# A change to a kernel

A Trainium2 kernel in raw Bass. Each change is traced through the code before it is run; then its result is given, and at the end why.

## The inputs

From the reference program:

~~~python
kernel_name = 'mk_xattn_ffn_d2_seqx_r8_c4bdf8'
~~~

The reference program's inputs, by name, type and shape:

~~~text
x: float32 [16, 64, 512]
ctx_4096: float32 [16, 64, 512]
mask_BxSxS2_ff0: float32 [16, 64, 64]
L0_xattn_wq: float32 [512, 4096]
L0_xattn_wk: float32 [512, 1024]
L0_xattn_wv: float32 [512, 1024]
L0_xattn_wo: float32 [4096, 512]
L0_ffn_w_gate: float32 [1376, 512]
L0_ffn_w_up: float32 [1376, 512]
L0_ffn_w_down: float32 [512, 1376]
L1_xattn_Wq: float32 [512, 4096]
L1_xattn_Wk: float32 [512, 1024]
L1_xattn_Wv: float32 [512, 1024]
L1_xattn_Wo: float32 [4096, 512]
L1_xattn_q_norm_w: float32 [128]
L1_xattn_k_norm_w: float32 [128]
L1_ffn_gamma: float32 [512]
L1_ffn_beta: float32 [512]
L1_ffn_w1: float32 [512, 512]
L1_ffn_b1: float32 [512]
L1_ffn_w3: float32 [512, 512]
L1_ffn_b3: float32 [512]
~~~

## The kernel

This version passes the check below. Parts that the changes do not touch are left out, as marked.

~~~python
from contextlib import ExitStack
import concourse.bass as bass
from concourse import mybir
F32 = mybir.dt.float32
F32R = mybir.dt.float32r
BF16 = mybir.dt.bfloat16
I32 = mybir.dt.int32
ACT = mybir.ActivationFunctionType
ALU = mybir.AluOpType
AX = mybir.AxisListType
P = 128
NB, S, DM = 16, 64, 512
TOK = NB * S
NT = TOK // P
KT = DM // P
HD = 128
NQ, NKV = 32, 8
GROUP = NQ // NKV
BANK = 512
HALF = TOK // BANK
# ... lines 21 to 25 left out
ROUND = 1.5 * 2.0 ** 23
QMAX = 127.0
class Count:
    def __init__(self, sem, per=0, credit=0):
        self.sem, self.per, self.credit = sem, per, credit
    def start(self, eng):
        eng.sem_inc(self.sem, self.credit)
    def need(self, eng, it, n):
        assert n + self.credit > 0
        eng.wait_ge(self.sem, it * self.per + (self.credit + n))
class Chain:
    def __init__(self, eng, sem, per=0):
        self.eng, self.sem, self.per, self.n = eng, sem, per, 0
    def step(self, ins, it=0):
        self.n += 1
        ins.then_inc(self.sem, 1)
        self.eng.wait_ge(self.sem, it * self.per + self.n)
class State:
    pass
def split_product(eng, out, terms, first=True, last=True):
# ... lines 46 to 53 left out
def columns(tile, together):
    if tile.shape[2] == TOK:
        return tile[:].rearrange("p k (w b s) -> p k w b s", b=NB, w=1)
    if together:
        return tile[:].rearrange("p k (b w s) -> p k w b s", b=NB, w=2)
    return tile[:].rearrange("p k (w b s) -> p k w b s", b=NB, w=2)
RAW_SLOTS = 4
# ... lines 61 to 66 stand in the diff
class AttentionWeights:
    def __init__(self, st, tag, wq, wk, wv, wo):
        self.raw, self.tag = st.w_raw, tag
        self.landed = [st.sem(f"{tag}_w_landed{i}") for i in range(RAW_SLOTS)]
        self.rounded, self.split = st.sem(f"{tag}_w_rounded"), st.sem(f"{tag}_w_split")
        self.qkv = {C_Q: wq.rearrange("(k p) (g n) -> p g k n", p=P, n=HD),
                    C_K: wk.rearrange("(k p) (g n) -> p g k n", p=P, n=HD),
                    C_V: wv.rearrange("(k p) (g n) -> p g k n", p=P, n=HD)}
        self.wo = wo.rearrange("(g p) n -> p g n", p=HD)
        self.turns = [(0, c) for c in (C_K, C_V, C_Q, C_Q + 1, C_Q + 2, C_Q + 3)]
        for g in range(NKV):
            self.turns += [(g, C_O + i) for i in range(GROUP)]
            if g + 1 < NKV:
                self.turns += [(g + 1, c) for c in (C_Q, C_Q + 1, C_K, C_V, C_Q + 2, C_Q + 3)]
        self.turn_of = {what: n for n, what in enumerate(self.turns)}
    def place(self, nc, scope):
        self.hi, self.lo = (scope.enter_context(nc.sbuf_tensor(f"{self.tag}_w_{n}", [P, CHUNKS, BANK], F32R))
                            for n in ("hi", "lo"))
# ... lines 85 to 97 left out
    def round_chunk(self, eng, n):
        eng.wait_ge(self.landed[n % RAW_SLOTS], 16 * (n // RAW_SLOTS + 1))
        eng.activation(self.hi[:, self.turns[n][1]], self.raw[:, n % RAW_SLOTS], ACT.Copy).then_inc(self.rounded, 1)
    def split_chunk(self, eng, n):
        chunk = self.turns[n][1]
        eng.wait_ge(self.rounded, n + 1)
        eng.tensor_tensor(self.lo[:, chunk], self.raw[:, n % RAW_SLOTS], raw(self.hi[:, chunk]), ALU.subtract)\
           .then_inc(self.split, 1)
# ... lines 106 to 112 left out
def rsqrt(chain, eng, v, y, t, it=0):
# ... lines 114 to 121 left out
def scale_rows(eng, st, chain, stage, h):
    some = slice(4 * h, 4 * h + 4)
    eng.wait_ge(st.stats_done, NT * stage + 4 * h + 4)
    for t in range(4 * h, 4 * h + 4):
        ins = eng.bn_aggr(st.agg[:, t], st.stats[:, t])
    chain.step(ins)
    chain.step(eng.tensor_scalar(st.var[:, some], st.agg[:, some, 1], LN_EPS, None, ALU.add))
    chain.step(rsqrt(chain, eng, st.var[:, some], st.rstd[:, some], st.tmp[:, some]))
# ... lines 130 to 147 stand in the diff
        return tile[:, :, 0, 2 * t:2 * t + 2, :]
    def ctx_src(self, t):
        part = slice(t % 4 * P, (t % 4 + 1) * P)
        return self.ctx_stage[t // 4][:, :, part].rearrange("p k (b s) -> p k b s", b=2)
    def x_src(self, t):
        return self.bank[t][:].rearrange("p (k b s) -> p k b s", k=KT, b=2)
# ... lines 154 to 180 stand in the diff
        eng.wait_ge(self.st.ctx_landed[t // 2], 16 * (self.ctx_round + 1))
        eng.activation(self.ctx_dest(self.hi, t), self.ctx_src(t), ACT.Copy).then_inc(self.ctx_rounded, 1)
    def lower_ctx(self, eng, t):
        eng.wait_ge(self.ctx_rounded, t + 1)
        eng.tensor_tensor(self.ctx_dest(self.lo, t), self.ctx_src(t), raw(self.ctx_dest(self.hi, t)), ALU.subtract)\
           .then_inc(self.ctx_split[t // 2], 1)
class QuantFfn:
# ... lines 188 to 192 left out
    def __init__(self, nc, st, scope, tag, gamma, beta, w1, b1, w3, b3, out):
        def sb(name, shape, dt=F32):
            return scope.enter_context(nc.sbuf_tensor(f"{tag}_{name}", shape, dt))
        def sem(name):
            return st.sem(f"{tag}_{name}")
        self.st = st
        self.flip_of = {what: n for n, what in enumerate(self.FLIPS)}
        self.weights = [w.rearrange("(o p) i -> p o i", p=P) for w in (w1, w3)]
        self.row_sources = {"gamma": gamma, "beta": beta, "b1": b1, "b3": b3}
        self.out_rows = out.rearrange("b s d -> (b s) d").rearrange("(t p) d -> p t d", p=P)
        def on_keys(name, shape, dt=F32):
            return scope.enter_context(nc.sbuf_tensor(f"{tag}_{name}", shape, dt, side="right"))
# ... lines 205 to 223 left out
    def share(self, banks, job_of, room, proj_full, proj_drained):
        self.proj, self.turned = banks
        self.job_of, self.room, self.proj_full, self.proj_drained = job_of, room, proj_full, proj_drained
    def load(self, eng):
        eng.dma_start(self.w_raw[:, 0], self.weights[0]).then_inc(self.w_landed[0], 16)
        for name, row in self.rows.items():
            eng.dma_start(row[:], self.row_sources[name].partition_broadcast(P)).then_inc(self.rows_landed, 16)
        eng.dma_start(self.w_raw[:, 1], self.weights[1]).then_inc(self.w_landed[1], 16)
    def store(self, eng):
# ... lines 233 to 238 left out
        eng.wait_ge(self.out_landed, 16 * NT)
# ... lines 240 to 254 left out
    def turn_weights(self, eng, l):
        eng.wait_ge(self.w_lined, KT * (l + 1))
# ... lines 257 to 263 left out
    def spread_weight_row(self, eng, l):
# ... lines 265 to 270 left out
        last.then_inc(self.proj_full, 1)
    def copy_weights(self, eng, l):
        for k in range(KT):
            flip = self.flip_of["w", l, k]
            eng.wait_ge(self.flipped, flip + 1)
            eng.activation(self.w_t[:, l, k], self.turned[flip % 2][:], ACT.Copy, bias=-ROUND).then_inc(self.copied, 1)
    def copy_weight_row(self, eng, l):
        job = self.job_of["row", l]
        eng.wait_ge(self.proj_full, job + 1)
        eng.tensor_copy(self.w_row[:, l], self.proj[job % 4][:]).then_inc(self.proj_drained, 1)
    def take_stats(self, eng, t):
        eng.bn_stats(self.st.stats[:, t], self.st.x[:, t]).then_inc(self.stats_taken, 1)
# ... lines 283 to 293 left out
    def normalise(self, eng, t):
        eng.wait_ge(self.scaled, t // 4 + 1)
        eng.activation(self.y[:, t], self.st.x[:, t], ACT.Identity, bias=self.shift[:, t:t + 1],
                       scale=self.rstd[:, t:t + 1]).then_inc(self.normed, 1)
    def weigh(self, eng, t):
        if t == 0:
            eng.wait_ge(self.rows_landed, 64)
        eng.wait_ge(self.normed, t + 1)
        eng.tensor_tensor(self.y[:, t], self.y[:, t], self.rows["gamma"][:], ALU.mult).then_inc(self.weighted, 1)
    def shift_rows(self, eng, t):
        eng.wait_ge(self.weighted, t + 1)
        eng.tensor_tensor(self.y[:, t], self.y[:, t], self.rows["beta"][:], ALU.add).then_inc(self.offset, 1)
# ... lines 306 to 327 left out
    def turn(self, eng, n):
        l, t = self.ITEMS[n]
        flip = self.flip_of["x", n]
        eng.wait_ge(self.lined, n + 1)
        need(eng, self.copied, flip - 1)
        for k in range(KT):
            last = eng.transpose(self.turned[flip % 2][:, k * P:(k + 1) * P], self.y[:, t, k * P:(k + 1) * P],
                                 self.st.ident[:])
        last.then_inc(self.flipped, 1)
# ... lines 337 to 343 left out
    def multiply(self, eng, n):
        l, t = self.ITEMS[n]
        job = self.job_of["x", n]
        eng.wait_ge(self.copied, max(self.flip_of["x", n], self.flip_of["w", l, KT - 1]) + 1)
# ... lines 348 to 351 left out
        last.then_inc(self.proj_full, 1)
    def dequant(self, eng, n):
        l, t = self.ITEMS[n]
        job = self.job_of["x", n]
        eng.wait_ge(self.proj_full, job + 1)
        eng.wait_ge(self.proj_drained, self.job_of["row", l] + 1)
        eng.scalar_tensor_tensor(self.y[:, t], self.proj[job % 4][:], self.scale[:, n:n + 1], self.w_row[:, l],
                                 ALU.mult, ALU.mult).then_inc(self.proj_drained, 1)
    def bias(self, eng, n):
        l, t = self.ITEMS[n]
        eng.wait_ge(self.proj_drained, self.job_of["x", n] + 1)
        eng.tensor_tensor(self.y[:, t], self.y[:, t], self.rows["b1"][:], ALU.add).then_inc(self.biased, 1)
# ... lines 364 to 373 left out
def attention(nc, st, tag, rope, weights, source=None, following=None, tail=None):
    KL = S if rope else 2 * S
    KVH = NBH * KL // (2 * P)
    TKH = NBH * KL // BANK
    SJ = TJ = TKH
    UNITS = 4 * NKV
# ... lines 380 to 394 left out
    proj_job, turn_job, att_job, turned_by = {}, {}, {}, {}
    def number(*what):
        proj_job[what] = len(proj_job)
# ... lines 398 to 434 left out
    with ExitStack() as ctx:
        def sb(name, shape, dt=F32):
            return ctx.enter_context(nc.sbuf_tensor(f"{tag}_{name}", shape, dt))
        def sem(name):
            return st.sem(f"{tag}_{name}")
# ... lines 440 to 457 left out
        sco = [ctx.enter_context(nc.psum_tensor(f"{tag}_sco{i}", [P, BANK], F32)) for i in range(2)]
        att = [ctx.enter_context(nc.psum_tensor(f"{tag}_att{i}", [P, BANK], F32)) for i in range(2)]
        proj_full, proj_drained = sem("proj_full"), sem("proj_drained")
        sco_full, sco_drained = sem("sco_full"), sem("sco_drained")
# ... lines 462 to 465 left out
        if rope:
            rotated, shifted, expd, mask_landed = sem("rotated"), sem("shifted"), sem("expd"), sem("mask_landed")
            x_landed = [sem(f"x_landed{t}") for t in range(NT)]
            tables_landed, norm_landed, ident_zero = sem("tables_landed"), sem("norm_landed"), sem("ident_zero")
        else:
            q_squared, bounded, normed_late = sem("q_squared"), sem("bounded"), sem("normed_late")
            k_summed, k_rooted, k_scaled = sem("k_summed"), sem("k_rooted"), sem("k_scaled")
        chained = sem("dve_chained")
# ... lines 474 to 479 stand in the diff
        def heads(ap):
            return ap.rearrange("p (k n) -> p k n", k=KT)
        def o_slice(tile, u, i):
# ... lines 483 to 490 left out
        def att_room(*what):
            before = att_job[what] - 2
            kind = att_kind[before] if before >= 0 else None
            turned = turned_by[kind] + 1 if kind in turned_by else 0
            return turned, (2 * kind[1] + kind[2] + 1 if kind and kind[0] == "out" else 0)
        def room(eng, job):
            need(eng, proj_drained, job - 3)
        if tail:
            tail.share((proj, sco), proj_job, room, proj_full, proj_drained)
# ... lines 500 to 502 left out
        def _(eng):
# ... lines 504 to 515 left out
            if rope:
                for g in range(2):
                    eng.dma_start(mask_sb[64 * g:64 * g + 64], source["mask"].rearrange("b q k -> q b k")).then_inc(mask_landed, 16)
                for i, name in enumerate(("q_norm", "k_norm")):
                    eng.dma_start(norm_w[:, i:i + 1], source[name].rearrange("(p a) -> p a", a=1)).then_inc(norm_landed, 16)
            for n in range(RAW_SLOTS + 2 if rope else RAW_SLOTS, len(weights.turns)):
                weights.load(eng, n)
            if following:
                eng.wait_ge(w_split, len(weights.turns))
                following.load_first(eng)
            if tail:
                eng.wait_ge(proj_full, proj_job["q", UNITS - 1, 1] + 1)
# ... lines 528 to 530 left out
        def _(eng):
            def kv_job(g, h, j):
                job = proj_job["kv", g, h, j]
                eng.wait_ge(w_split, weights.ready(g, C_V))
                if g == 0 and rope:
                    eng.wait_ge(intake.ctx_split[2 * h + j], 2)
                elif g == 0:
                    eng.wait_ge(intake.ctx_split[2 * h + j // 2], j % 2 + 1)
                    eng.wait_ge(intake.x_split, 4 * h + j + 1)
# ... lines 540 to 547 left out
                last.then_inc(proj_full, 1)
            def q_job(u, a):
                g, h, chunk = u // 4, u % 4 // 2, C_Q + 2 * (u % 2) + a
                job = proj_job["q", u, a]
                eng.wait_ge(w_split, weights.ready(g, chunk))
                if rope and g == 0:
                    eng.wait_ge(intake.x_split, 4 * h + 4)
                room(eng, job)
                split_product(eng, proj[job % 4][:], [
                    (heads(w_hi[:, chunk])[:, k], heads(w_lo[:, chunk])[:, k], x_cols(st.kv_hi, k, h), x_cols(st.kv_lo, k, h))
                    for k in range(KT)]).then_inc(proj_full, 1)
            def q_sums(u):
# ... lines 560 to 569 left out
                last.then_inc(proj_full, 1)
            def turn_keys(g, h):
                need(eng, sco_drained, SJ * key_unit(g, h))
                if g == 0 and h == 0:
                    eng.wait_ge(intake.x_split, 4)
# ... lines 575 to 583 left out
            def scores(u):
# ... lines 585 to 587 left out
                else:
                    eng.wait_ge(proj_drained, proj_job["q", u, 1] + 1)
                eng.wait_ge(keys_copied, TKH * (2 * g + h + 1))
                for i in range(SJ):
                    job = u * SJ + i
                    need(eng, sco_drained, job - 1)
# ... lines 594 to 604 left out
            def turn(u):
                flat = probs[:, u % 2].rearrange("p b k -> p (b k)")
                eng.wait_ge(normed, u + 1)
                for i in range(TJ):
                    turned, out = att_room("turn", u, i)
                    if u == 0:
                        eng.wait_ge(intake.x_split, NT)
                    need(eng, turned_copied, turned)
                    need(eng, out_drained, out)
                    if i:
                        eng.wait_ge(normed_late, u + 1)
                    bank = att_bank("turn", u, i)
                    for c in range(4):
                        last = eng.transpose(bank[:, c * P:(c + 1) * P], flat[:, (4 * i + c) * P:(4 * i + c + 1) * P],
                                             st.ident[:])
                    last.then_inc(att_full, 1)
            def weigh(u):
                g, h = u // 4, u % 4 // 2
                room = [att_room("out", u, i) for i in range(2)]
                eng.wait_ge(v_copied, KVH * (2 * g + h + 1))
                if rope:
                    eng.wait_ge(turned_copied, max(turned_by["turn", u, 0] + 1, room[0][0], room[1][0]))
                    need(eng, out_drained, max(room[0][1], room[1][1]))
                    for c in range(4):
                        cols, tile = slice(c * P, (c + 1) * P), NBH // 2 * h + c
                        for i in range(2):
                            rows = slice(S * i, S * i + S)
                            last = eng.matmul(att_bank("out", u, i)[:, cols], v_rows[rows, tile], probs_t[rows, u % 2, cols],
                                              start=True, stop=True)
                            if c == 3:
                                last.then_inc(att_full, 1)
                    return
                for i in range(2):
                    eng.wait_ge(turned_copied, max(turned_by["turn", u, i] + 1, room[i][0]))
                    need(eng, out_drained, room[i][1])
                    for c in range(4):
                        cols = slice(c * P, (c + 1) * P)
                        last = eng.matmul(att_bank("out", u, i)[:, cols], v_rows[:, NBH * h + 4 * i + c], probs_t[:, i, cols],
                                          start=True, stop=True)
                    last.then_inc(att_full, 1)
            def project(g, h, t, p):
                job = proj_job["out", g, h, t]
                eng.wait_ge(w_split, weights.ready(g, C_O + 2 * p + 1))
                eng.wait_ge(out_drained, 2 * (4 * g + 2 * h + p + 1))
                if p == 0:
                    room(eng, job)
                last = split_product(eng, proj[job % 4][:], [
                    (o_hi[:, a, 2 * t:2 * t + 2, :], o_lo[:, a, 2 * t:2 * t + 2, :], w_hi[:, C_O + a], w_lo[:, C_O + a])
                    for a in (2 * p, 2 * p + 1)], first=(p == 0), last=(p == 1))
                if p == 1:
                    last.then_inc(proj_full, 1)
# ... lines 656 to 718 left out
            if not tail:
                fill_rest(work[:3])
                scores(u + 1)
                turn(u)
# ... lines 723 to 736 stand in the diff
            for p in range(2):
                project(g, 0, 2, p)
            turn(u)
            for p in range(2):
                project(g, 0, 3, p)
# ... lines 742 to 746 left out
            eng.wait_ge(sco_drained, SJ * UNITS)
# ... lines 748 to 768 left out
        def _(eng):
# ... lines 770 to 782 left out
            def rope_q(u, i):
# ... lines 784 to 786 left out
                eng.wait_ge(proj_full, job + 1)
# ... lines 788 to 793 left out
            def take_k(g, h, j):
# ... lines 795 to 798 left out
                if j % 2 == 1:
                    i = j // 2
                    eng.tensor_reduce(k_sum[:, 4 * i:4 * i + 4], k_squares[:, i], AX.X, ALU.add).then_inc(k_summed, 1)
# ... lines 802 to 805 left out
            def take_q(u, a):
# ... lines 807 to 810 left out
                if u == 2:
                    eng.wait_ge(intake.ctx_split[3], 2)
                eng.tensor_copy(q_cols[:, u % 4, :, a, :], proj[job % 4][:].rearrange("p (b s) -> p b s", s=S))\
                   .then_inc(proj_drained, 1)
            def q_means(u):
# ... lines 816 to 818 left out
                eng.wait_ge(proj_full, job + 1)
                eng.tensor_scalar(q_mean[:, u % 2], proj[job % 4][:, 0:NBH], 1.0 / HD, RMS_EPS, ALU.mult, ALU.add)\
                   .then_inc(proj_drained, 1)
            def q_refine(u):
                if rope:
                    return
                eng.wait_ge(proj_drained, proj_job["sum", u] + 1)
                chain.step(rsqrt(chain, eng, q_mean[:, u % 2], q_rms[:, u % 2], q_tmp[:, u % 2]))
            def scale_scores(u):
# ... lines 828 to 840 left out
                eng.scalar_tensor_tensor(probs[:, u % 2], bank, SM_SCALE, mask_sb[:, NBH * h:NBH * (h + 1)],
                                         ALU.mult, ALU.add).then_inc(sco_drained, 1)
                eng.wait_ge(sco_drained, u + 1)
# ... lines 844 to 847 left out
            def add_up(u):
                if rope:
                    eng.wait_ge(expd, u + 1)
                    chain.step(eng.tensor_reduce(total[:, u % 2], probs[:, u % 2], AX.X, ALU.add))
                    eng.reciprocal(total[:, u % 2], total[:, u % 2]).then_inc(inverted, 1)
                    return
                eng.wait_ge(sco_drained, SJ * (u + 1))
                eng.reciprocal(total[:, u % 2], total[:, u % 2]).then_inc(inverted, 1)
                eng.wait_ge(inverted, u + 1)
                half = probs[:, u % 2, NBH // 2:]
                eng.tensor_tensor(half, half, total[:, u % 2, NBH // 2:].unsqueeze(2)
                                  .broadcast_to([P, NBH // 2, KL]), ALU.mult).then_inc(normed_late, 1)
            def out_low(u):
                for i in range(2):
                    eng.wait_ge(out_rounded, 2 * u + i + 1)
                    bank = att_bank("out", u, i)[:].rearrange("p (b g s) -> p b g s", g=2, s=S)
                    eng.tensor_tensor(o_slice(o_lo, u, i), bank, raw(o_slice(o_hi, u, i)), ALU.subtract)\
                       .then_inc(out_drained, 1)
            def add_out(g, h, t):
                job, row = proj_job["out", g, h, t], 4 * h + t
                eng.wait_ge(proj_full, job + 1)
                eng.tensor_tensor(st.x[:, row], proj[job % 4][:], st.x[:, row], ALU.add).then_inc(proj_drained, 1)
                if g == NKV - 1:
# ... lines 871 to 877 stand in the diff
                    add_out(*what[1:])
                elif rope:
                    rope_k(*what[1:])
                else:
                    take_k(*what[1:])
            def first_stats(t):
                eng.wait_ge(x_landed[t], 16)
                eng.bn_stats(st.stats[:, t], st.x[:, t]).then_inc(st.stats_done, 1)
# ... lines 886 to 910 left out
            else:
# ... lines 912 to 921 left out
                for t in range(LATE_STATS, NT):
                    eng.bn_stats(st.stats[:, t], st.x[:, t]).then_inc(st.stats_done, 1)
# ... lines 924 to 962 left out
            if not tail:
                eng.wait_ge(norm_landed, 32)
                eng.scalar_tensor_tensor(st.qk_norm[:], norm_w[:, 0:1], SM_SCALE, norm_w[:, 1:2], ALU.mult, ALU.mult)\
                   .then_inc(st.qk_ready, 1)
                add_out(g, 0, 1)
                add_up(u)
# ... lines 969 to 981 stand in the diff
            add_out(g, 0, 1)
            scale_scores(u + 1)
            tail.scale_weights(eng, chain, 0)
            add_up(u + 1)
            out_low(u)
# ... lines 987 to 1012 left out
        def _(eng):
# ... lines 1014 to 1018 left out
            def copy_v(g, h, j):
                job, half, pair = proj_job["kv", g, h, j], 2 * g + h, tile_of(h, j)
                bank = proj[job % 4][:].rearrange("p (b w d) -> p b w d", b=2, w=2)
                eng.wait_ge(proj_full, job + 1)
# ... lines 1023 to 1027 left out
            def square_q(u, a):
# ... lines 1029 to 1031 left out
                eng.wait_ge(proj_full, job + 1)
# ... lines 1033 to 1042 left out
            def exponentials(u):
# ... lines 1044 to 1048 left out
                for b in range(NBH):
# ... lines 1050 to 1054 left out
                    if c == NBH // SJ - 1:
                        ins.then_inc(sco_drained, 1)
            def copy_turned(u):
                for i in range(TJ):
                    slot = u % 2 if rope else i
                    eng.wait_ge(att_full, att_job["turn", u, i] + 1)
                    eng.activation(probs_t[:, slot], att_bank("turn", u, i)[:], ACT.Copy).then_inc(turned_copied, 1)
            def round_out(u):
# ... lines 1063 to 1073 stand in the diff
                                    (st.rope_cos, "rope_cos"), (st.rope_sin, "rope_sin")):
                    eng.dma_start(table[:], source[name]).then_inc(tables_landed, 16)
                round_w(0, C_K, C_V)
                for t in range(4):
# ... lines 1078 to 1137 left out
                    round_w(g, *range(C_O, C_O + GROUP))
            u = UNITS - 2
            exponentials(u)
            copy_turned(u)
# ... lines 1142 to 1149 stand in the diff
            round_out(u + 1)
            tail.copy_weights(eng, 0)
            for t in range(4):
                tail.normalise(eng, t)
# ... lines 1154 to 1171 left out
        def _(eng):
# ... lines 1173 to 1177 left out
            def rotate(*what):
# ... lines 1179 to 1181 left out
                eng.wait_ge(proj_drained, proj_job[what] + 1)
# ... lines 1183 to 1186 left out
                else:
                    u, g = what[1:]
                    if u == 2:
                        eng.wait_ge(intake.ctx_split[3], 2)
                    dst = q_cols[:, u % 4, :, g, :]
                    a, b = (t[:, r % 2].rearrange("p (b s) -> p b s", s=S) for t in (turn_a, turn_b))
                eng.tensor_tensor(dst, a, b, ALU.add).then_inc(rotated, 1)
# ... lines 1194 to 1201 left out
            def normalise(u):
                eng.wait_ge(inverted, u + 1)
                n = NBH if rope else NBH // 2
                eng.tensor_tensor(probs[:, u % 2, 0:n], probs[:, u % 2, 0:n],
                                  total[:, u % 2, 0:n].unsqueeze(2).broadcast_to([P, n, KL]), ALU.mult)\
                   .then_inc(normed, 1)
            if rope:
# ... lines 1209 to 1216 left out
                eng.wait_ge(st.rows_scaled, 1)
# ... lines 1218 to 1228 left out
            else:
# ... lines 1230 to 1232 left out
                eng.wait_ge(st.rows_scaled, 6)
# ... lines 1234 to 1256 left out
                    split_w(g, C_O, C_O + 1)
                rotate("q", u + 2, 1)
                if n == 0:
                    split_w(g, C_O + 2, C_O + 3)
# ... lines 1261 to 1266 stand in the diff
            for t in range(4):
                tail.weigh(eng, t)
                tail.shift_rows(eng, t)
                if t == 1:
# ... lines 1271 to 1291 left out
class FfnWeights:
    def __init__(self, st, tag, w_gate_t, w_up_t, w_down_t):
        self.raw, self.tag = st.w_raw, tag
        self.landed = [Count(st.sem(f"{tag}_landed{i}"), 16) for i in range(3)]
# ... lines 1296 to 1305 stand in the diff
        return self.raw[0:m, 2] if i == 2 else self.raw[:, i].rearrange("p (k n) -> p k n", k=KT)[:, :, 0:m]
    def load(self, eng, i, c, m):
        part = slice(c * P, c * P + m) if isinstance(c, int) else bass.ds(c * P, m)
        src = self.down[part, :] if i == 2 else self.gate_up[i][:, :, part]
        eng.dma_start(self.dest(i, m), src).then_inc(self.landed[i].sem, 16)
# ... lines 1311 to 1314 left out
    def round_chunk(self, eng, i, c, ahead, sub, m):
        self.landed[i].need(eng, c, 16 * (ahead + 1))
        eng.activation(self.part(self.gu_hi, self.down_hi, i, c + ahead, sub, m), self.dest(i, m), ACT.Copy)\
           .then_inc(self.rounded.sem, 1)
    def split_chunk(self, eng, i, c, ahead, sub, m):
        self.rounded.need(eng, c, 3 * ahead + i + 1)
        hi, lo = (self.part(gu, down, i, c + ahead, sub, m)
                  for gu, down in ((self.gu_hi, self.down_hi), (self.gu_lo, self.down_lo)))
        eng.tensor_tensor(lo, self.dest(i, m), raw(hi), ALU.subtract).then_inc(self.split.sem, 1)
# ... lines 1324 to 1327 left out
def int_ffn(nc, st, tag, weights, following):
    QBITS = 128.0
    PAIRS = 2 * HALF
    with ExitStack() as ctx:
        def sb(name, shape, dt=F32):
# ... lines 1333 to 1340 stand in the diff
        split = weights.split
        pair_full = count("pair_full", HALF, 2 * HALF)
        pair_drained = count("pair_drained", HALF, PAIRS)
        gated = count("gated", HALF)
        measured = count("measured", HALF)
        floored = count("floored", HALF)
        signed = count("signed", HALF, HALF)
        clipped = count("clipped", HALF, HALF)
        primed = st.sem(f"{tag}_primed")
        out_full = st.sem(f"{tag}_out_full")
# ... lines 1351 to 1357 stand in the diff
        def out_bank(t):
            return banks[(t + 4) % 8]
        def width(c):
            return P if c < WIDE else REST
        def chunk_passes(eng, body):
            passes = (WIDE - 2) // 2
            body(0, 0, P, P)
            with eng.Fori(0, passes) as it2:
                for sub in (1, 2):
                    body(it2 * 2 + sub, sub % 2, P, P)
# ... lines 1368 to 1376 stand in the diff
                for i in range(3):
                    split.need(eng, c, i + 1)
                    weights.load(eng, i, c + 1, m)
            load_ctx(eng, st, st.spare, 0)
            following.load(eng, 3)
# ... lines 1382 to 1388 left out
        def _(eng):
            def body(c, sub, m, m_next):
# ... lines 1391 to 1397 left out
                for h in range(HALF):
                    pair_full.need(eng, c, h + 1)
                    pair_drained.need(eng, c, h + 1 - HALF)
                    eng.activation(act[:m, h], banks[4 * sub + 2 * h][:m], ACT.Silu, scale=1.0 / QBITS).then_inc(gated.sem, 1)
                    pair_drained.need(eng, c, h + 1)
# ... lines 1403 to 1413 stand in the diff
            for t in range(NT):
                eng.wait_ge(out_full, t + 1)
                if t == 1:
                    signed.need(eng, 0, CF * HALF)
                if t >= 2:
                    eng.wait_ge(out_signed, t - 1)
                eng.activation(mag[:, t % 2], out_bank(t)[:], ACT.Abs, scale=QBITS)
                eng.activation(sign[:, t % 2], out_bank(t)[:], ACT.Sign).then_inc(out_measured, 1)
# ... lines 1422 to 1429 stand in the diff
                if m_next:
                    for i in range(3):
                        weights.split_chunk(eng, i, c, 1, 1 - sub, m_next)
                for h in range(HALF):
                    floored.need(eng, c, h + 1)
                    eng.tensor_tensor(val[:m, h], flo[:m, h], sign[:m, h], ALU.mult).then_inc(signed.sem, 1)
            chunk_passes(eng, body)
        @block.vector
        def _(eng):
            pair_drained.start(eng)
# ... lines 1440 to 1452 stand in the diff
                chain.n = 0
                def multiply(h):
                    gated.need(eng, c, h + 1)
                    clipped.need(eng, c, h + 1 - HALF)
                    eng.tensor_tensor(val[:m, h], banks[4 * sub + 2 * h + 1][:m], act[:m, h], ALU.mult)\
# ... lines 1458 to 1473 left out
            for t in range(NT):
                eng.wait_ge(out_measured, t + 1)
                out_chain.step(floor_steps(out_chain, eng, 0, P, t % 2))
                eng.tensor_tensor(val[:, t % 2], flo[:, t % 2], sign[:, t % 2], ALU.mult).then_inc(out_signed, 1)
                eng.wait_ge(out_signed, t + 1)
                eng.scalar_tensor_tensor(st.x[:, t], val[:, t % 2], QBITS - 1, st.x[:, t], ALU.min, ALU.add).then_inc(out_added, 1)
                if t < LATE_STATS:
                    eng.wait_ge(out_added, t + 1)
                    eng.bn_stats(st.stats[:, t], st.x[:, t]).then_inc(st.stats_done, 1)
                if t == 4:
                    scale_rows(eng, st, rows_chain, 2, 0)
# ... lines 1485 to 1505 stand in the diff
            split.need(eng, 0, 3 * CF)
            for t in range(NT):
                if t % (NT // HALF) == 0:
                    clipped.need(eng, 0, CF * HALF - 1 + t // (NT // HALF))
# ... lines 1510 to 1515 left out
def build(nc, a, out):
    st = State()
    with ExitStack() as ctx:
        st.sem = lambda name: ctx.enter_context(nc.semaphore(name))
        def sb(name, shape, dt=F32):
            return ctx.enter_context(nc.sbuf_tensor(name, shape, dt))
        st.x = sb("x_rows", [P, NT, DM])
        st.ident, st.ones = sb("ident", [P, P]), sb("ones", [P, P])
        st.qk_norm = sb("qk_norm", [P, 1])
        st.stats = sb("stats", [P, NT, 6])
        st.agg = sb("agg", [P, NT, 2])
        st.var, st.rstd, st.tmp, st.shift = (sb(n, [P, NT]) for n in ("var", "rstd", "tmp", "shift"))
        st.w_raw, st.spare = sb("w_raw", [P, RAW_SLOTS, BANK]), sb("spare", [P, 4, BANK])
        st.stats_done, st.rows_scaled = st.sem("stats_done"), st.sem("rows_scaled")
        st.consts, st.qk_ready = st.sem("consts"), st.sem("qk_ready")
        st.ctx_landed = [st.sem(f"ctx_landed{i}") for i in range(4)]
        st.ctx_cols = a["ctx_t"].rearrange("(k p) t -> p k t", p=P)
        def columns_scope(tag, n, side="left"):
            scope = ExitStack()
            st.kv_hi, st.kv_lo = (scope.enter_context(nc.sbuf_tensor(f"{tag}_{part}", [P, KT, n], F32R, side=side))
                                  for part in ("hi", "lo"))
            return scope
# ... lines 1538 to 1552 stand in the diff
            ffn = QuantFfn(nc, st, scope, "ffn1", a["gamma"], a["beta"], a["w1"], a["b1"], a["w3"], a["b3"], out)
            attention(nc, st, "att1", False, second, tail=ffn)
LAYOUT = [
    ("x", "x", False), ("mask", "mask_BxSxS2_ff0", False),
# ... lines 1557 to 1563 left out
def kernel(**inputs):
# ... lines 1565 to 1568 left out
    for name, given, turn in LAYOUT:
# ... lines 1570 to 1576 left out
    arrays["rope_cos_rows"] = np.ascontiguousarray(np.tile(arrays["rope_cos"].T, (2, 1)))
    arrays["rope_sin_rows"] = np.ascontiguousarray(np.tile(np.concatenate([-np.sin(ang), np.sin(ang)]).astype(np.float32).T, (2, 1)))
# ... lines 1579 to 1585 left out
~~~

## The check

Each version is built for the chip and then run in the instruction-level simulator with its race detector on. The run must end, and the outputs must be finite and agree with the reference within bounds. A version can fail by a data race, a semaphore race, a deadlock, NaN or inf, wrong values, a read of memory that it has not written, or a refusal by the build. The simulator fills memory that was never written with NaN and refuses most reads of bytes that still belong to an earlier tile.

## Change 1, to the kernel above

~~~diff
--- before.py
+++ after.py
@@ -61,6 +61,7 @@
 C_K, C_V, C_Q, C_O = 0, 1, 2, 2 + GROUP
 CHUNKS = 2 + 2 * GROUP
 LATE_STATS = 5
+EARLY_STATS = 6
 def need(eng, sem, n):
     if n > 0:
         eng.wait_ge(sem, n)
@@ -130,18 +131,22 @@
     eng.scalar_tensor_tensor(st.shift[:, some], st.agg[:, some, 0], -1.0, st.rstd[:, some], ALU.mult, ALU.mult)\
        .then_inc(st.rows_scaled, 1)
 class Intake:
-    def __init__(self, st, tag, stage, xn, banks, bank_of, together=False, ctx_stage=None, ctx_round=0):
+    def __init__(self, st, tag, stage, xn, banks, bank_of, together=False, ctx_stage=None, ctx_round=0,
+                 dest=None, first=0):
         def sem(name):
             return st.sem(f"{tag}_{name}")
         self.st, self.stage, self.xn, self.ctx_stage, self.ctx_round = st, stage, xn, ctx_stage, ctx_round
         self.bank = [banks[i] for i in bank_of]
-        self.user = [max([s for s in range(t) if bank_of[s] == bank_of[t]], default=-1) for t in range(NT)]
-        self.x_source = 0 if st.kv_hi.shape[2] == TOK else 1
-        self.hi, self.lo = columns(st.kv_hi, together), columns(st.kv_lo, together)
-        self.xn_done = [sem(f"xn_done{h}") for h in range(HALF)]
+        self.first = first
+        self.user = [max([s for s in range(first, t) if bank_of[s] == bank_of[t]], default=first - 1) for t in range(NT)]
+        hi, lo = dest or (st.kv_hi, st.kv_lo)
+        self.x_source = 0 if hi.shape[2] == TOK else 1
+        self.hi, self.lo = columns(hi, together), columns(lo, together)
+        self.xn_done = [sem(f"xn_done{i}") for i in range(NT // 2)]
         self.turned, self.x_rounded, self.x_split = sem("x_turned"), sem("x_rounded"), sem("x_split")
-        self.ctx_rounded = sem("ctx_rounded")
-        self.ctx_split = [sem(f"ctx_split{i}") for i in range(NT // 2)]
+        if ctx_stage:
+            self.ctx_rounded = sem("ctx_rounded")
+            self.ctx_split = [sem(f"ctx_split{i}") for i in range(NT // 2)]
     def x_dest(self, tile, t):
         return tile[:, :, self.x_source, 2 * t:2 * t + 2, :]
     def ctx_dest(self, tile, t):
@@ -154,27 +159,27 @@
     def normalise(self, eng, t):
         st, ring = self.st, len(self.xn)
         eng.wait_ge(st.rows_scaled, HALF * self.stage + t // 4 + 1)
-        need(eng, self.turned, t - ring + 1)
+        need(eng, self.turned, t - ring + 1 - self.first)
         eng.tensor_scalar(self.xn[t % ring], st.x[:, t], st.agg[:, t, 0:1], st.rstd[:, t:t + 1],
-                          ALU.subtract, ALU.mult).then_inc(self.xn_done[t // 4], 1)
+                          ALU.subtract, ALU.mult).then_inc(self.xn_done[t // 2], 1)
     def normalise_late(self, eng, t):
         st, ring = self.st, len(self.xn)
         eng.wait_ge(st.rows_scaled, HALF * self.stage + t // 4 + 1)
-        need(eng, self.turned, t - ring + 1)
+        need(eng, self.turned, t - ring + 1 - self.first)
         eng.activation(self.xn[t % ring], st.x[:, t], ACT.Identity, bias=st.shift[:, t:t + 1], scale=st.rstd[:, t:t + 1])\
-           .then_inc(self.xn_done[t // 4], 1)
+           .then_inc(self.xn_done[t // 2], 1)
     def turn(self, eng, t):
         xn = self.xn[t % len(self.xn)]
-        eng.wait_ge(self.xn_done[t // 4], t % 4 + 1)
-        need(eng, self.x_split, self.user[t] + 1)
+        eng.wait_ge(self.xn_done[t // 2], t % 2 + 1)
+        need(eng, self.x_split, self.user[t] + 1 - self.first)
         for k in range(KT):
             last = eng.transpose(self.bank[t][:, k * P:(k + 1) * P], xn[:, k * P:(k + 1) * P], self.st.ident[:])
         last.then_inc(self.turned, 1)
     def round_x(self, eng, t):
-        eng.wait_ge(self.turned, t + 1)
+        eng.wait_ge(self.turned, t + 1 - self.first)
         eng.activation(self.x_dest(self.hi, t), self.x_src(t), ACT.Copy).then_inc(self.x_rounded, 1)
     def lower_x(self, eng, t):
-        eng.wait_ge(self.x_rounded, t + 1)
+        eng.wait_ge(self.x_rounded, t + 1 - self.first)
         eng.tensor_tensor(self.x_dest(self.lo, t), self.x_src(t), raw(self.x_dest(self.hi, t)), ALU.subtract)\
            .then_inc(self.x_split, 1)
     def round_ctx(self, eng, t):
@@ -474,6 +479,8 @@
         late_stage = q_cols[:, 2:4].rearrange("p u b g s -> p (u b g s)").rearrange("p (k n) -> p k n", k=KT)
         intake = Intake(st, f"{tag}_in", 0 if rope else 2, [probs_t[:, 0], probs_t[:, 1]], att + sco, (0, 1, 2, 3, 0, 1, 0, 1),
                         not rope, [st.spare, late_stage], 0 if rope else 1)
+        if following:
+            early = Intake(st, f"{tag}_early", 1, [st.spare[:, i] for i in range(4)], sco, (0, 1) * 4, dest=following.columns)
         block = ctx.enter_context(nc.Block())
         def x_cols(tile, k, h):
             return columns(tile, not rope)[:, k, 1, NBH * h:NBH * (h + 1), :]
@@ -723,14 +730,21 @@
                 project(g, 0, 3, 0)
                 weigh(u)
                 project(g, 0, 3, 1)
+                turn(u + 1)
                 project(g, 1, 0, 0)
                 project(g, 1, 1, 0)
-                turn(u + 1)
+                weigh(u + 1)
                 project(g, 1, 2, 0)
-                weigh(u + 1)
                 project(g, 1, 3, 0)
-                for t in range(4):
-                    project(g, 1, t, 1)
+                project(g, 1, 0, 1)
+                eng.wait_ge(sco_drained, SJ * UNITS)
+                early.turn(eng, 0)
+                early.turn(eng, 1)
+                project(g, 1, 1, 1)
+                early.turn(eng, 2)
+                early.turn(eng, 3)
+                project(g, 1, 2, 1)
+                project(g, 1, 3, 1)
                 return
             fill_rest(work[:2])
             scores(u + 1)
@@ -871,7 +885,7 @@
                     eng.wait_ge(proj_drained, job + 1)
                     if tail:
                         tail.take_stats(eng, row)
-                    else:
+                    elif row < EARLY_STATS:
                         eng.bn_stats(st.stats[:, row], st.x[:, row]).then_inc(st.stats_done, 1)
             def take(what):
                 if what[0] == "out":
@@ -969,13 +983,19 @@
                 q_refine(u + 1)
                 add_out(g, 0, 2)
                 scale_scores(u + 1)
+                add_up(u + 1)
+                out_low(u)
                 add_out(g, 0, 3)
-                out_low(u)
-                add_up(u + 1)
                 scale_rows(eng, st, chain, 1, 0)
                 out_low(u + 1)
-                for t in range(4):
-                    add_out(g, 1, t)
+                add_out(g, 1, 0)
+                early.lower_x(eng, 0)
+                early.lower_x(eng, 1)
+                add_out(g, 1, 1)
+                early.lower_x(eng, 2)
+                early.lower_x(eng, 3)
+                add_out(g, 1, 2)
+                add_out(g, 1, 3)
                 return
             add_up(u)
             q_refine(u + 1)
@@ -1063,11 +1083,6 @@
                 for i in range(2):
                     eng.wait_ge(att_full, att_job["out", u, i] + 1)
                     bank = att_bank("out", u, i)[:].rearrange("p (b g s) -> p b g s", g=2, s=S)
-                    if i == 0:
-                        g, h = u // 4, u % 4 // 2
-                        done = (g, 0) if h == 1 else (g - 1, 1)
-                        if done[0] >= 0:
-                            eng.wait_ge(proj_full, proj_job["out", *done, 3] + 1)
                     eng.activation(o_slice(o_hi, u, i), bank, ACT.Copy).then_inc(out_rounded, 1)
             if rope:
                 for table, name in ((st.rope_cos_rows, "rope_cos_rows"), (st.rope_sin_rows, "rope_sin_rows"),
@@ -1142,8 +1157,14 @@
             exponentials(u + 1)
             round_out(u)
             if not tail:
+                following.round_chunk(eng, 0, 0, 0, 0, P)
+                following.round_chunk(eng, 1, 0, 0, 0, P)
                 copy_turned(u + 1)
                 round_out(u + 1)
+                for t in range(4):
+                    early.normalise_late(eng, t)
+                for t in range(4):
+                    early.round_x(eng, t)
                 return
             tail.spread_scales(eng, 0)
             copy_turned(u + 1)
@@ -1261,6 +1282,9 @@
             normalise(UNITS - 2)
             if not tail:
                 normalise(UNITS - 1)
+                eng.wait_ge(st.rows_scaled, HALF + 1)
+                following.split_chunk(eng, 0, 0, 0, 0, P)
+                following.split_chunk(eng, 1, 0, 0, 0, P)
                 return
             normalise(UNITS - 1)
             tail.round_weights(eng, 0)
@@ -1296,10 +1320,15 @@
         self.rounded = Count(st.sem(f"{tag}_rounded"), 3)
         self.split = Count(st.sem(f"{tag}_split"), 3, 3)
         self.gate_up = [m.rearrange("(k p) i -> p k i", p=P) for m in (w_gate_t, w_up_t)]
-        self.down = w_down_t
+        self.down, self.down_hi, self.down_lo = w_down_t, None, None
+    def share(self, hi, lo):
+        flat_hi, flat_lo = (t[:].rearrange("p k t -> p (k t)") for t in (hi, lo))
+        n = KT * TOK
+        self.columns = [flat_hi[:, i * n:(i + 1) * n].rearrange("p (k t) -> p k t", k=KT) for i in range(2)]
+        n = 4 * KT * P
+        self.gu_hi, self.gu_lo = (flat_lo[:, i * n:(i + 1) * n].rearrange("p (a b k n) -> p a b k n", a=2, b=2, k=KT)
+                                  for i in range(2))
     def place(self, nc, scope):
-        self.gu_hi, self.gu_lo = (scope.enter_context(nc.sbuf_tensor(f"{self.tag}_gu_{n}", [P, 2, 2, KT, P], F32R))
-                                  for n in ("hi", "lo"))
         self.down_hi, self.down_lo = (scope.enter_context(nc.sbuf_tensor(f"{self.tag}_down_{n}", [P, CF, DM], F32R))
                                       for n in ("hi", "lo"))
     def dest(self, i, m):
@@ -1333,8 +1362,9 @@
             return ctx.enter_context(nc.sbuf_tensor(f"{tag}_{name}", shape, dt))
         hid = sb("hid", [P, CF, TOK], F32R)
         down_hi, down_lo, gu_hi, gu_lo = weights.down_hi, weights.down_lo, weights.gu_hi, weights.gu_lo
-        act, val, mag, sign, rnd, over, flo = (
-            sb(n, [P, 2, BANK]) for n in ("act", "val", "mag", "sign", "rnd", "over", "flo"))
+        act, val, mag, sign, flo = (sb(n, [P, 2, BANK]) for n in ("act", "val", "mag", "sign", "flo"))
+        rnd = sb("rnd", [P, BANK])
+        x_hi, x_lo = weights.columns
         banks = [ctx.enter_context(nc.psum_tensor(f"{tag}_bank{i}", [P, BANK], F32)) for i in range(8)]
         def count(name, per, credit=0):
             return Count(st.sem(f"{tag}_{name}"), per, credit)
@@ -1351,7 +1381,8 @@
         out_measured, out_signed, out_added = (st.sem(f"{tag}_out_{n}") for n in ("measured", "signed", "added"))
         chained = st.sem(f"{tag}_chained")
         STEPS = 2 * HALF
-        intake = Intake(st, f"{tag}_in", 1, [act[:, 0], act[:, 1], val[:, 0], val[:, 1]], banks[4:], (0, 1, 2, 3, 0, 1, 2, 3))
+        intake = Intake(st, f"{tag}_in", 1, [act[:, 0], act[:, 1], val[:, 0], val[:, 1]], banks[4:], (0, 1, 2, 3, 0, 1, 2, 3),
+                        dest=weights.columns, first=4)
         block = ctx.enter_context(nc.Block())
         def x_cols(tile, k, h):
             return tile[:, k, BANK * h:BANK * (h + 1)]
@@ -1368,9 +1399,9 @@
             for c in range(2 * passes + 1, CF):
                 body(c, c % 2, width(c), width(c + 1) if c + 1 < CF else 0)
         def floor_steps(chain, eng, it, m, h):
-            chain.step(eng.tensor_scalar(rnd[:m, h], mag[:m, h], QBITS, ROUND, ALU.min, ALU.add), it)
-            chain.step(eng.scalar_tensor_tensor(over[:m, h], rnd[:m, h], ROUND, mag[:m, h], ALU.subtract, ALU.is_gt), it)
-            return eng.scalar_tensor_tensor(flo[:m, h], rnd[:m, h], ROUND, over[:m, h], ALU.subtract, ALU.subtract)
+            chain.step(eng.tensor_scalar(rnd[:m], mag[:m, h], QBITS, ROUND, ALU.min, ALU.add), it)
+            chain.step(eng.scalar_tensor_tensor(flo[:m, h], rnd[:m], ROUND, mag[:m, h], ALU.subtract, ALU.is_gt), it)
+            return eng.scalar_tensor_tensor(flo[:m, h], rnd[:m], ROUND, flo[:m, h], ALU.subtract, ALU.subtract)
         @block.sync
         def _(eng):
             def load_next(c, m):
@@ -1403,11 +1434,9 @@
                     signed.need(eng, c, h + 1 - HALF)
                     eng.activation(mag[:m, h], val[:m, h], ACT.Abs)
                     eng.activation(sign[:m, h], val[:m, h], ACT.Sign).then_inc(measured.sem, 1)
-            weights.round_chunk(eng, 0, 0, 0, 0, P)
-            weights.round_chunk(eng, 1, 0, 0, 0, P)
-            for t in range(4):
-                intake.round_x(eng, t)
             weights.round_chunk(eng, 2, 0, 0, 0, P)
+            intake.normalise_late(eng, 6)
+            intake.normalise_late(eng, 7)
             eng.activation(mag[:, 0, 0:1], st.ones[:, 0:1], ACT.Silu).then_inc(primed, 1)
             eng.wait_ge(primed, 1)
             chunk_passes(eng, body)
@@ -1422,8 +1451,6 @@
         @block.gpsimd
         def _(eng):
             signed.start(eng)
-            weights.split_chunk(eng, 0, 0, 0, 0, P)
-            weights.split_chunk(eng, 1, 0, 0, 0, P)
             eng.wait_ge(st.rows_scaled, 4)
             weights.split_chunk(eng, 2, 0, 0, 0, P)
             def body(c, sub, m, m_next):
@@ -1440,13 +1467,11 @@
             clipped.start(eng)
             chain = Chain(eng, chained, STEPS)
             rows_chain = Chain(eng, st.sem(f"{tag}_rows_chained"))
-            for t in range(4):
-                intake.normalise(eng, t)
-            for t in range(4):
-                intake.lower_x(eng, t)
+            for t in range(EARLY_STATS, NT):
+                eng.bn_stats(st.stats[:, t], st.x[:, t]).then_inc(st.stats_done, 1)
             scale_rows(eng, st, rows_chain, 1, 1)
-            for t in range(4, NT):
-                intake.normalise(eng, t)
+            intake.normalise(eng, 4)
+            intake.normalise(eng, 5)
             for t in range(4, NT):
                 intake.lower_x(eng, t)
             def body(c, sub, m, m_next):
@@ -1485,21 +1510,18 @@
         @block.tensor
         def _(eng):
             pair_full.start(eng)
-            for t in range(4):
-                intake.turn(eng, t)
             def body(c, sub, m, m_next):
                 split.need(eng, c, 2)
                 for h in range(HALF):
-                    if isinstance(c, int) and c == 0:
-                        eng.wait_ge(intake.x_split, 4 * h + 4)
+                    if isinstance(c, int) and c == 0 and h == 1:
+                        for t in range(4, NT):
+                            intake.turn(eng, t)
+                        eng.wait_ge(intake.x_split, 4)
                     pair_drained.need(eng, c, h + 1 - PAIRS)
                     for i in range(2):
-                        if isinstance(c, int) and c == 0 and h == 0 and i == 1:
-                            for t in range(4, NT):
-                                intake.turn(eng, t)
                         last = split_product(eng, banks[4 * sub + 2 * h + i][:m], [
                             (gu_hi[:, sub, i, k, 0:m], gu_lo[:, sub, i, k, 0:m],
-                             x_cols(st.kv_hi, k, h), x_cols(st.kv_lo, k, h))
+                             x_cols(x_hi, k, h), x_cols(x_lo, k, h))
                             for k in range(KT)])
                     last.then_inc(pair_full.sem, 1)
             chunk_passes(eng, body)
@@ -1538,15 +1560,17 @@
         first = AttentionWeights(st, "att0", a["wq0"], a["wk0"], a["wv0"], a["wo0"])
         inner = FfnWeights(st, "ffn0", a["gate_t"], a["up_t"], a["down_t"])
         second = AttentionWeights(st, "att1", a["wq1"], a["wk1"], a["wv1"], a["wo1"])
-        with columns_scope("kv0", 2 * TOK) as scope:
-            st.rope_cos, st.rope_sin = (scope.enter_context(nc.sbuf_tensor(n, [P, S], F32)) for n in ("rope_cos", "rope_sin"))
-            st.rope_cos_rows, st.rope_sin_rows = (
-                scope.enter_context(nc.sbuf_tensor(n, [P, HD], F32)) for n in ("rope_cos_rows", "rope_sin_rows"))
-            first.place(nc, scope)
-            attention(nc, st, "att0", True, first, source=a, following=inner)
-        with columns_scope("x1", TOK) as scope:
-            inner.place(nc, scope)
-            int_ffn(nc, st, "ffn0", inner, second)
+        with columns_scope("kv0", 2 * TOK):
+            inner.share(st.kv_hi, st.kv_lo)
+            with ExitStack() as scope:
+                st.rope_cos, st.rope_sin = (scope.enter_context(nc.sbuf_tensor(n, [P, S], F32)) for n in ("rope_cos", "rope_sin"))
+                st.rope_cos_rows, st.rope_sin_rows = (
+                    scope.enter_context(nc.sbuf_tensor(n, [P, HD], F32)) for n in ("rope_cos_rows", "rope_sin_rows"))
+                first.place(nc, scope)
+                attention(nc, st, "att0", True, first, source=a, following=inner)
+            with ExitStack() as scope:
+                inner.place(nc, scope)
+                int_ffn(nc, st, "ffn0", inner, second)
         with ExitStack() as scope:
             second.place(nc, scope)
             columns_scope("kv1", 2 * TOK, side="right").close()
~~~

### Trace

1. The hunks in order.
- `EARLY_STATS = 6`.
- `Intake` gains `dest`, `first`, four `xn_done` semaphores (one per pair), and ctx semaphores only with `ctx_stage`. Its `normalise`, `turn`, `round_x`, `lower_x` counts subtract `first`.
- `attention`: an `early` intake over `st.spare`, banks `sco`, destination `following.columns`.
- PE tail: `turn(u + 1)` and `weigh(u + 1)` move, and `early.turn` 0..3 is added.
- Vector: `bn_stats` only for rows under 6; the tail is reordered with `early.lower_x`.
- Scalar: `round_out` loses its `proj_full` wait; the tail gains two `round_chunk`, four `normalise_late`, four `round_x`.
- GpSimd: two `split_chunk` after `rows_scaled`.
- `FfnWeights.share`: x columns in kv_hi, gate/up halves in kv_lo.
- `int_ffn`: `rnd` is one slot, `over` is gone, its intake has `first=4`, and `turn` 4..7 moves to h == 1.
- `build`: kv0 lives across both phases.

2. Layout of `share`. kv_hi is [P, 4, 2048], so 8192 elements flat; `columns` are 0..4095 and 4096..8191. In kv_lo, `n = 4 * KT * P` = 2048, so gu_hi is 0..2047 and gu_lo is 2048..4095. The shape 2·2·4·128 equals 2048. `columns[i].shape[2]` is 1024 = TOK, so `x_source` is 0 and `x_cols(x_hi, k, h)` indexes matching columns. Shapes close.

3. Does the early write into kv_lo and kv_hi meet attention's PE reads? `following.round_chunk` sits after `exponentials(u + 1)` on ScalarE, which needs the drained scores of unit 31. `scores(31)` on PE follows every q and kv product, and the Trainium skill (TensorE) states that matmuls start and complete in program order. So the reads are over. `split_chunk` waits `rounded`, hence is later still; `round_x` is later on ScalarE. `lower_x` waits `x_rounded`. Ordered.

4. Raw data for these chunks. Sync does `eng.wait_ge(w_split, len(weights.turns))` then `following.load_first(eng)`; `round_chunk` waits `landed` 16. The group 7 output chunks are split before unit 31's scores are scaled, because `add_out(g, 0, 2)` needs `project(g, 0, 2, 1)`. So the load cannot wait on work behind `copy_turned(31)`. `down_hi` is None here, but only i = 0, 1 are used; the body of `part` is left out. The place where `split` gets its credit is left out too.

5. The tail as a schedule, u = 30, g = 7.
- Vector: `scale_scores(31)`, `add_up(31)` (needs `expd` 32), `out_low(30)`, `add_out(g, 0, 3)`, `scale_rows`, `out_low(31)`.
- PE: `weigh(30)`, `project(g, 0, 3, 1)`, `turn(31)` (normed 32, from GpSimd after `add_up(31)`), `project(g, 1, 0, 0)` (out_drained 62 = units 0..30), `weigh(31)`.
- Scalar: `exponentials(31)`, `round_out(30)`, chunks, `copy_turned(31)`, `round_out(31)`.

`out_low(30)` needs `round_out(30)`, which needs `weigh(30)`, already issued. `project(g, 1, 3, 0)` reuses the bank of (g, 0, 3), drained by `add_out(g, 0, 3)`, whose product precedes it. `project(g, 1, 0, 1)` needs 64, given by `out_low(31)` before any early work. No cycle.

6. Early pipeline. `normalise_late(0)` waits `rows_scaled` 2·1+0+1 = 3. Stage 0 gives 2 and `scale_rows(…, 1, 0)` the third, after `stats_done` 8+4 = 12, reached by rows 0..3. PE `turn(0)`, `turn(1)` wait `xn_done[0]` 1 and 2; `user` is -1. `turn(2)` and `turn(3)` wait `x_split` 1 and 2. Vector does `lower_x(0)`, `lower_x(1)` after `add_out(g, 1, 0)`, whose product precedes `turn(0)`. `add_out(g, 1, 1)` needs `project(g, 1, 1, 1)`, which PE issues before `turn(2)`. Scalar `round_x(2)` waits `turned` 3. It ends.

7. PSUM banks. `eng.wait_ge(sco_drained, SJ * UNITS)` is 1·32 (KL = 64, SJ = 1), one increment per unit, so both score banks are free. Within a bank, read by ScalarE, then by VectorE after `x_rounded`, then PE after `x_split`. The bank rule of the Trainium skill (PSUM) holds.

8. `st.spare` was the ctx stage. Its readers as the ctx stage finished before the kv products waiting `ctx_split`. `load_ctx(eng, st, st.spare, 0)` is in the next Block. Is there a barrier between Blocks? In the passing code the first ScalarE instruction of `int_ffn` wrote reallocated memory with only a DMA wait on it, while attention's PE could still be working, so its scopes may rely on one. The x columns 0..511, read by PE at c = 0, h = 0 without a wait on `early.x_split`, may rely on it as well.

9. Stats. Attention adds 6, giving 14. `range(EARLY_STATS, NT)` adds rows 6, 7, giving 16 = NT·1+4+4. Closed.

10. `int_ffn` intake with `first=4`. `user[4..7]` is 3, so the need is 3+1-4 = 0. `xn_done[2]` comes from VectorE, `xn_done[3]` from ScalarE, so no semaphore mixes engines. `eng.wait_ge(intake.x_split, 4)` covers rows 4..7.

11. `turn(4)` reads act[:, 0], and now follows the h = 0 `pair_full`. Can ScalarE's Silu at h = 0 overwrite act[:, 0] first? The `for h` loop of that body is printed in full and holds no `round_x`; the second half's `round_x` calls therefore sit in the left-out lines ahead of it, and wait `turned` up to 4. ScalarE then cannot reach Silu before all four transposes, provided they are there. `val` follows `gated`. Banks 4..7 are next written at c = 1, after `x_split` 4. No deadlock: PE reaches the turns without any h = 0 drain.

12. `floor_steps`. `rnd` and `flo` are each waited through `chain.step` before use; the third op reads flo in place with an identical pattern. The result is (rnd − ROUND) − over as before. flo is now rewritten one step earlier, but GpSimd's read in the previous chunk ends before `signed`, which the clip of that chunk needs. With one `rnd`, h = 1's first op overwrites what h = 0's third reads, same engine: write after read. The Trainium skill (VectorE) has the next op start only after the pipe drains, and the reads precede the writes.

13. The removed wait in `round_out`. It kept o_hi until the previous half's `project(…, 3, 1)` was done. Unit p appears to write heads 2p, 2p+1, read by `project(…, p)`. In the printed tail, `project(g, 0, 3, 0)` precedes `weigh(30)` and `project(g, 0, 3, 1)` precedes `weigh(31)`, so `att_full` carries the order. In the att1 tail both parts are issued right after `turn(u)`; its `weigh(u)` is left out. The steady-state filling is left out, so whether all projections of the earlier half precede `weigh` there cannot be seen. This stays open.

14. Space in `int_ffn`. Columns plus gate/up grow from 32+16 to 64 KiB; `over` and half of `rnd` give back 6. Fixed: x 16, raw 8, spare 8, ident and ones 1, kv 64 = 97 KiB. Working tiles: 5·4+2 = 22. hid and down take 8 KiB per chunk of CF. About 208 KiB admits CF up to 11; CF is left out, so the total cannot be formed.

15. Weighing. Every printed chain of waits closes. The riskiest new access is the early overwrite of o_hi without the `proj_full` wait; in the tail it is closed by `project(g, 0, 3, 0)` standing before `weigh(u)`. What remains is the unseen mid-loop order (a data race) and the tight space. The forecast is a pass.

Verdict before the run: it passes the check (chance of passing: 72 in 100).

### Result

The version passed the check. It also gave the right result on a Trainium2 chip.

## Why change 1 passed

A near version failed with a semaphore race:

~~~text
SemaphoreRace: PE (I-7374) waits for semaphore $188 ffn0_in_xn_done1 >= 1, which can be met by DVE (I-7027) (incremented it to 1) and also by Activation (I-6677) (incremented it to 3), Activation (I-6679) (incremented it to 4): on hardware the wait may pass after either.
~~~

From that version to this one:

~~~diff
--- before.py
+++ after.py
@@ -143,8 +143,9 @@
         self.x_source = 0 if hi.shape[2] == TOK else 1
         self.hi, self.lo = columns(hi, together), columns(lo, together)
-        self.xn_done = [sem(f"xn_done{h}") for h in range(HALF)]
+        self.xn_done = [sem(f"xn_done{i}") for i in range(NT // 2)]
         self.turned, self.x_rounded, self.x_split = sem("x_turned"), sem("x_rounded"), sem("x_split")
-        self.ctx_rounded = sem("ctx_rounded")
-        self.ctx_split = [sem(f"ctx_split{i}") for i in range(NT // 2)]
+        if ctx_stage:
+            self.ctx_rounded = sem("ctx_rounded")
+            self.ctx_split = [sem(f"ctx_split{i}") for i in range(NT // 2)]
     def x_dest(self, tile, t):
         return tile[:, :, self.x_source, 2 * t:2 * t + 2, :]
@@ -161,5 +162,5 @@
         need(eng, self.turned, t - ring + 1 - self.first)
         eng.tensor_scalar(self.xn[t % ring], st.x[:, t], st.agg[:, t, 0:1], st.rstd[:, t:t + 1],
-                          ALU.subtract, ALU.mult).then_inc(self.xn_done[t // 4], 1)
+                          ALU.subtract, ALU.mult).then_inc(self.xn_done[t // 2], 1)
     def normalise_late(self, eng, t):
         st, ring = self.st, len(self.xn)
@@ -167,8 +168,8 @@
         need(eng, self.turned, t - ring + 1 - self.first)
         eng.activation(self.xn[t % ring], st.x[:, t], ACT.Identity, bias=st.shift[:, t:t + 1], scale=st.rstd[:, t:t + 1])\
-           .then_inc(self.xn_done[t // 4], 1)
+           .then_inc(self.xn_done[t // 2], 1)
     def turn(self, eng, t):
         xn = self.xn[t % len(self.xn)]
-        eng.wait_ge(self.xn_done[t // 4], t % 4 + 1)
+        eng.wait_ge(self.xn_done[t // 2], t % 2 + 1)
         need(eng, self.x_split, self.user[t] + 1 - self.first)
         for k in range(KT):
~~~

The easiest break was a semaphore shared by two engines. Stage 1's rows 4..7 are now normalised by two queues: VectorE runs `intake.normalise(eng, 4)` and `(eng, 5)`, ScalarE runs `intake.normalise_late(eng, 6)` and `(eng, 7)`. Nothing orders one pair after the other.

The near version counted all four on `self.xn_done[t // 4]`, that is index 1, and `turn(4)` waited for `t % 4 + 1` = 1. The message names it: PE waits for `ffn0_in_xn_done1 >= 1`, which DVE can meet (raising it to 1) and Activation too (to 3 and 4). If row 6 or 7 finished first, PE could transpose `act[:, 0]` before row 4 was in it. The wait is `turn(4)`'s: of the rows on index 1, only row 4 gives `t % 4 + 1` = 1.

This version has `NT // 2` = 4 semaphores and increments `self.xn_done[t // 2]`. Rows 4 and 5 use index 2, from VectorE alone; rows 6 and 7 use index 3, from ScalarE alone. `t % 2 + 1` then names one row in one queue's order. The rule, that a wait must not be satisfiable by different unordered increments, comes from the message. In the early intake ScalarE makes all four increments, on indices 0 and 1.

The near version on a chip: not run.

The trace in hindsight. Step 10 decided it: `xn_done[2]` from VectorE, `xn_done[3]` from ScalarE, "so no semaphore mixes engines". Step 15 ranked o_hi as riskiest instead, though the near version's message points to step 10's semaphores.

Step 12 is false in "has the next op start only after the pipe drains": the VectorE page adds that an op that is not held starts earlier. The run reported no race on `rnd`.

Steps 3, 4, 11, 12 and 13 rested partly on left-out lines: the waits in `exponentials`, `part` and the credit's start, the `round_x` calls, the clip, the mid-loop projections. Step 8 inferred a barrier from the earlier code. The pass settles these for the simulator, and step 14's space for the build. The separate chip run gave the right result; it does not prove each ordering.

To carry over. When a change divides a loop's producers between two engines, check for each wait on a completion semaphore that every increment it does not count is ordered after the wait or after the increments it counts, and recount the index and threshold for each row.
